# A change to a kernel

A Trainium2 kernel in raw Bass. Each change is traced through the code before it is run; then its result is given, and at the end why.

## The inputs

From the reference program:

~~~python
kernel_name = 'mk_vit_tower_d1_tok_img512_r4_bef040'
~~~

The reference program's inputs, by name, type and shape:

~~~text
x: float32 [128, 3, 224, 224]
L0_tok_W: float32 [128, 2352]
L0_tok_b: float32 [128]
L0_tok_class_token: float32 [1, 128]
L0_tok_pos_embed: float32 [65, 128]
L0_attn_W_ih: float32 [512, 128]
L0_attn_W_hh: float32 [512, 128]
L0_attn_b_ih: float32 [512]
L0_attn_b_hh: float32 [512]
L0_ffn_router_w: float32 [16, 128]
L0_ffn_router_b: float32 [16]
L0_ffn_w1: float32 [16, 512, 128]
L0_ffn_b1: float32 [16, 512]
L0_ffn_w2: float32 [16, 128, 512]
L0_ffn_b2: float32 [16, 128]
~~~

## The kernel

This version passes the check below. Parts that the changes do not touch are left out, as marked.

~~~python
from contextlib import ExitStack
import numpy as np
import concourse.bass as bass
from concourse import mybir
P = 128
B, C, IMG, GRID, HID = 128, 3, 224, 8, 128
PATCH = IMG // GRID
IN_D = C * PATCH * PATCH
T = GRID * GRID + 1
# ... lines 10 to 16 stand in the diff
HALVES = 2
ROWS = HALVES * P
CAP = TOKENS + ROWS
TILES_B = (2 * TOKENS - E) // ROWS + E
ROW = HID + 2
EPS = 1e-5
W_SCALE = 1024.0
G_SCALE = 256.0
E_SCALE = 256.0
PIECE = 256
PIECES = E * 2 * FF // PIECE
UG = 8
# ... lines 29 to 37 stand in the diff
C_ID, C_TRI, C_ONE, C_IOTA, C_EBASE, C_TOK, C_BSC, C_POW, C_J = np.cumsum([0, P, P, P, UG * E, E, T, 4, 1]).tolist()
C_END = C_J + 1
def constants():
    c = np.zeros((P, C_END), np.float32)
    c[:, C_ID:C_TRI] = np.eye(P)
    c[:, C_TRI:C_ONE] = np.triu(np.ones((P, P)), 1)
    c[:, C_ONE:C_IOTA] = 1.0
    c[:, C_IOTA:C_EBASE] = np.tile(np.arange(E) - E, UG)
# ... lines 46 to 49 left out
    c[:, C_J] = ROWS * np.arange(P)
    return c
def tower(nc, x, w, w_rest, cls, pos, w_ih, w_hh, b_ih, b_hh, rw, rb, we, b1, b2, const, out):
    F32, F16, I32 = mybir.dt.float32, mybir.dt.float16, mybir.dt.int32
    ALU, ACT, AX = mybir.AluOpType, mybir.ActivationFunctionType, mybir.AxisListType
    ctx = ExitStack()
    with ctx:
        def sb(name, shape, dt=F32):
            return ctx.enter_context(nc.sbuf_tensor(name, shape, dt))
        def sem(name):
            return ctx.enter_context(nc.semaphore(name))
# ... lines 61 to 67 stand in the diff
        xraw = [patches[:, i] for i in range(NX)]
        xhi = [sb(f"xhi{i}", [P, KS, P], F16) for i in range(2)]
        xlo = [sb(f"xlo{i}", [P, KS, P], F16) for i in range(2)]
        ws = sb("ws", [P, KC + 1 - KS, HID])
        whi = sb("whi", [P, KS, HID], F16)
        wlo = sb("wlo", [P, KS, HID], F16)
        posr = sb("posr", [P, NPOS, HID])
        lbias = sb("lbias", [HID, 3, 4])
        rws = sb("rws", [HID, E])
        rbs = sb("rbs", [P, UG, E])
        ex_hi = sb("ex_hi", [P, E, 2, FF], F16)
        ex_lo = sb("ex_lo", [P, E, 2, FF], F16)
        ex_raw = sb("ex_raw", [P, 4, PIECE])
        late = ex_lo[:, E // 2:E, :, :].rearrange("p e m f -> p (e m f)").bitcast(F32)
        ws_raw = late[:, 0:KS * HID].rearrange("p (a b) -> p a b", a=KS)
        wih = late[:, KS * HID:(KS + 4) * HID].rearrange("p (a b) -> p a b", a=4)
        whh = late[:, (KS + 4) * HID:(KS + 8) * HID].rearrange("p (a b) -> p a b", a=4)
# ... lines 85 to 90 left out
        shift2 = sb("shift2", [P, 2])
        xn = sb("xn", [P, 2, HID])
        xT_hi = sb("xT_hi", [HID, 2, B], F16)
        xT_lo = sb("xT_lo", [HID, 2, B], F16)
        wih_hi = sb("wih_hi", [HID, 4, HID], F16)
# ... lines 96 to 111 stand in the diff
        top = sb("top", [P, 2, T])
        below = sb("below", [P, UG, E])
        cand = sb("cand", [P, UG, E])
        rest = sb("rest", [P, UG, E])
        oh = sb("oh", [P, 2, UG, E])
        own = sb("own", [P, 2, UG, E])
        mask16 = sb("mask16", [P, UG, E], F16)
        rank = sb("rank", [P, UG, E])
        second = sb("second", [P, UG])
# ... lines 121 to 123 left out
        count = sb("count", [P, E])
        slotf = sb("slotf", [P, 2, UG])
        slot_own = sb("slot_own", [P, 4, 2, UG], I32)
        tabs = sb("tabs", [P, 10, E])
        tab1 = sb("tab1", [P, 3])
        diagonals = sb("diagonals", [P, 2, TILES_B])
        tabi = sb("tabi", [1, 2, TILES_B], I32)
        padi = sb("padi", [1, E], I32)
        pad = sb("pad", [P, HALVES, ROW])
# ... lines 133 to 137 left out
        xt = [part(HALVES * ROW).rearrange("p (a w) -> p a w", a=HALVES) for _ in range(4)]
        dsti = [part(HALVES).bitcast(I32) for _ in range(NO)]
        tabj = part(2 * TILES_B).rearrange("p (a j) -> p a j", a=2)
        yo = [part(HALVES * HID).rearrange("p (a h) -> p a h", a=HALVES) for _ in range(NO)]
        xTs = [part(ROWS).bitcast(F16) for _ in range(2)]
        hhi = [part(FC * ROWS // 2).bitcast(F16) for _ in range(4)]
        hlo = [part(FC * ROWS // 2).bitcast(F16) for _ in range(4)]
        b2r = part(4 * HID).rearrange("p (a h) -> p a h", a=4)
        bk = [patches[:, i, 0:2 * CT, :] for i in range(NX)]
        bank = [ctx.enter_context(nc.psum_tensor(f"bank{i}", [P, 512], F32)) for i in range(8)]
        ps_tok = bank[0:2]
# ... lines 149 to 155 stand in the diff
        const_in = sem("const_in")
        w_in, ws_in = sem("w_in"), sem("ws_in")
        ones_in = sem("ones_in")
# ... lines 159 to 162 left out
        hi_done, lo_done, tok_done = sem("hi_done"), sem("lo_done"), sem("tok_done")
        h0_done, xn_done = sem("h0_done"), sem("xn_done")
        st1, st2, moments = sem("st1"), sem("st2"), sem("moments")
# ... lines 166 to 179 stand in the diff
        ex_hi_done, ex_lo_done = sem("ex_hi_done"), sem("ex_lo_done")
        plan, plan_diagonals = sem("plan"), sem("plan_diagonals")
        plan_ps, plan_done = sem("plan_ps"), sem("plan_done")
        pad_rows = sem("pad_rows")
# ... lines 184 to 190 stand in the diff
        y_out = [sem(f"y_out{i}") for i in range(NO)]
        bk_in = [sem(f"bk_in{i}") for i in range(NX)]
        under, exp_done, gate_done = sem("under"), sem("exp_done"), sem("gate_done")
# ... lines 194 to 200 stand in the diff
        def slots_a(eng, step, last=LAST_SLOT):
            for n in range(-5, last + 1):
                step(n)
        def slots_b(eng, step):
            for n in range(-3, TILES_B + 3):
                step(n)
# ... lines 207 to 221 stand in the diff
                first = ready(place(t)[0]) + 1
                if first > n:
                    n, room = first, 1
                if room == 0:
                    n, room = n + 1, (2 if n % 2 else 1) if t >= STARTS[4] else 1
# ... lines 227 to 229 left out
        def through(eng, s, t):
            eng.wait_ge(s, (t + 1))
# ... lines 232 to 236 left out
        def rows_of(region, row):
            return region[bass.ds(row, ROWS), :].rearrange("(p a) w -> p a w", a=HALVES)
        def rows_sent(eng, t):
            eng.wait_ge(sent_done[t % NP], (t // NP + 1) * 32)
# ... lines 241 to 244 left out
        def _(sp):
            def load_patches(t):
                q = (t - 1) % NX
                row = (t - 1) * IN_D
                sp.dma_start(xraw[q][:, 0:KC, :],
                             x[bass.ds(row, KC * P), :].rearrange("(p c) b -> p c b", c=KC)
                             ).then_inc(x_in[q], 16)
                sp.dma_start(xraw[q][0:KREST, KC, :], x[bass.ds(row + KC * P, KREST), :]
# ... lines 253 to 255 left out
            for dst, src in ((wih[:, :, :], w_ih), (whh[:, :, :], w_hh), (cst[:, :], const),
# ... lines 257 to 293 left out
            def step_b(n):
                j = n + 3
                if 0 <= j <= TILES_B - 1:
# ... lines 297 to 300 left out
                    sp.dma_start(xt[j % 4], rows_of(sent, row)).then_inc(xt_in[j % 4], 16)
                j = n + 1
                if 0 <= j <= TILES_B - 1:
# ... lines 304 to 306 left out
                    sp.dma_start(b2r[:, j % 4, :],
                                 b2[bass.ds(e, 1), :].rearrange("a h -> (a h)").partition_broadcast(P)
                                 ).then_inc(b2_in[j % 4], 16)
            slots_b(sp, step_b)
            for q in range(NO):
                sp.wait_ge(y_out[q], 16 * HALVES * len(range(q, TILES_B, NO)))
# ... lines 313 to 321 left out
            for m in range(steps):
                sp.wait_ge(add_b, (m + 1) * CT)
                sp.dma_start(out[:, m * CT:(m + 1) * CT, :], h1[:, m * CT:(m + 1) * CT, :]).then_inc(out_done, 16)
# ... lines 325 to 328 left out
        def _(act):
            act.dma_start(ws[:, 0:KC - KS, :], w[:, KS:KC, :]).then_inc(w_in, 16)
            act.dma_start(ws[0:KBIAS + 1, KC - KS, :], w_rest).then_inc(w_in, 16)
            act.dma_start(ws_raw, w[:, 0:KS, :]).then_inc(ws_in, 16)
            act.wait_ge(setup_dve, 1)
            act.activation(tc[:, 0:1], c2[:, 0:1], ACT.Tanh)
            act.wait_ge(w_in, 32)
            act.activation(ws[:, 0:KC - KS, :], ws[:, 0:KC - KS, :], ACT.Copy, scale=W_SCALE)
            act.activation(ws[0:KBIAS + 1, KC - KS, :], ws[0:KBIAS + 1, KC - KS, :], ACT.Copy,
                           scale=W_SCALE).then_inc(setup_act, 1)
            act.wait_ge(ws_in, 16)
            act.activation(whi[:, :, :], ws_raw, ACT.Copy, scale=W_SCALE).then_inc(setup_act, 1)
            def split(t, a, b):
                q, r = (t - 1) % NX, (t - 1) % 2
                return act.activation(xhi[r][:, a:b, :], xraw[q][:, a:b, :], ACT.Copy)
            def recurrent_weights():
# ... lines 345 to 351 stand in the diff
                if 0 <= n <= T - 1:
                    through(act, gates_ps, n)
# ... lines 354 to 360 stand in the diff
                t = n - 2
                if 0 <= t <= T - 1:
                    through(act, yT_ps, t)
                    if t >= 2:
                        through(act, logit_ps, t - 2)
                    act.activation(ynT[:, t % 2, :], ps_T[:, P:2 * P], ACT.Copy).then_inc(yT_done, 1)
                t = n + 4
                halved = 1 <= t <= T - 1
                if halved:
                    patches_in(act, t)
                    if t > 2:
                        act.wait_ge(tok_done, (t - 2))
# ... lines 373 to 379 stand in the diff
                    recurrent_weights()
# ... lines 381 to 390 stand in the diff
                    through(act, xT_ps, t)
# ... lines 392 to 404 stand in the diff
                    piece = ex_raw[:, n % 4, :]
                    act.activation(flat_hi[:, bass.ds(n * PIECE, PIECE)], piece, ACT.Copy, scale=E_SCALE)
                    act.activation(piece, piece, ACT.Copy, scale=E_SCALE).then_inc(ex_hi_done, 1)
# ... lines 408 to 411 left out
            for e in range(1, E, 2):
                row = act.value_load(padi[0:1, e:e + 1], min_val=0, max_val=E * CAP - ROWS)
                act.dma_start(rows_of(sent, row), pad[:, :, :]).then_inc(pads_act, 16)
            act.wait_ge(plan_done, 1)
            def gelu(n, half, e):
                act.wait_ge(up_ps, 2 * n + half + 1)
                up = ps_up(n, half)
                for i in range(2):
                    cols = slice(i * ROWS, (i + 1) * ROWS)
                    last = act.activation(up[:, cols], up[:, cols], ACT.Gelu,
                                          bias=b1s[:, bass.ds(e * FC + 2 * half + i, 1)], scale=1.0 / E_SCALE)
                last.then_inc(gelu_done, 1)
            def round_off(n, half):
# ... lines 425 to 427 left out
                act.activation(hhi[n % 4][:, half * 512:(half + 1) * 512], ps_up(n, half)[:, :],
                               ACT.Copy).then_inc(hhi_done, 1)
            def step_b(n):
                if 0 <= n <= TILES_B - 1:
                    e = act.value_load(tabi[0:1, 0, n:n + 1], min_val=0, max_val=E - 1)
                    gelu(n, 0, e)
                if 0 <= n - 1 <= TILES_B - 1:
                    round_off(n - 1, 1)
                if 0 <= n <= TILES_B - 1:
# ... lines 437 to 440 left out
            act.activation(lg[:, :, :], lg[:, :, :], ACT.Exp)
            act.activation(top[:, 1, :], top[:, 1, :], ACT.Exp).then_inc(exp_done, 1)
        @block.vector
        def _(dve):
# ... lines 445 to 451 stand in the diff
            dve.wait_ge(setup_dve, 1)
            dve.memset(pad[:, :, HID:HID + 1], NO_ROW)
            dve.wait_ge(setup_act, 2)
            dve.scalar_tensor_tensor(wlo[:, :, :].rearrange("p a b -> p (a b)"), ws_raw.rearrange("p a b -> p (a b)"),
                                     W_SCALE, whi[:, :, :].rearrange("p a b -> p (a b)"), ALU.mult,
                                     ALU.subtract).then_inc(setup_dve, 1)
            def constants_in():
                dve.wait_ge(first_in, 16 * N_FIRST)
                dve.tensor_copy(count[:, :], cst[:, C_EBASE:C_TOK])
                dve.tensor_copy(tag[:, :, 0], cst[:, C_TOK:C_BSC])
                dve.tensor_tensor(lbias[:, 2, :], lbias[:, 0, :], lbias[:, 1, :], ALU.add).then_inc(setup_dve, 1)
                dve.wait_ge(setup_dve, 3)
                dve.tensor_tensor(lbias[:, 2, :], lbias[:, 2, :], cst[:, C_BSC:C_POW], ALU.mult).then_inc(setup_dve, 1)
                dve.wait_ge(setup_act, 3)
                dve.scalar_tensor_tensor(wih_lo[:, :, :].rearrange("p a b -> p (a b)"),
                                         wih.rearrange("p a b -> p (a b)"), G_SCALE,
                                         wih_hi[:, :, :].rearrange("p a b -> p (a b)"), ALU.mult,
                                         ALU.subtract).then_inc(setup_dve, 1)
                dve.scalar_tensor_tensor(whh_lo[:, :, :].rearrange("p a b -> p (a b)"),
                                         whh.rearrange("p a b -> p (a b)"), 0.5 * G_SCALE,
                                         whh_hi[:, :, :].rearrange("p a b -> p (a b)"), ALU.mult,
                                         ALU.subtract).then_inc(setup_dve, 1)
            def step(n):
                t = n + 1
                if 0 <= t <= T - 1:
# ... lines 477 to 485 stand in the diff
                    src0 = h0[:, t0 % 4, :]
                    dve.wait_ge(pos_in[t0 % NPOS], (t0 // NPOS + 1) * 16)
                    if t0 == 0:
                        dve.wait_ge(first_in, 16 * N_FIRST)
                        dve.tensor_tensor(src0, h0[:, 3, :], posr[:, 0, :], ALU.mult).then_inc(h0_done, 1)
                    else:
                        dve.wait_ge(tok_done, t0)
                        dve.scalar_tensor_tensor(src0, ps_tok[t0 % 2][:, 0:HID], 1.0 / W_SCALE,
                                                 posr[:, t0 % NPOS, :], ALU.mult, ALU.mult).then_inc(h0_done, 1)
                if post:
                    through(dve, h_ps, t1)
                    src1 = h1[:, t1, :]
                    dve.scalar_tensor_tensor(src1, ps_h[:, 0:P], 0.5, h0[:, t1 % 4, :], ALU.mult,
                                             ALU.add).then_inc(h1_done, 1)
                if pre:
                    through(dve, h0_done, t0)
# ... lines 502 to 505 left out
                if pre:
                    through(dve, st1, t0)
# ... lines 508 to 512 left out
                if both:
                    ins.then_inc(moments, 1)
                    dve.wait_ge(moments, normed(n))
# ... lines 516 to 541 stand in the diff
                    dve.tensor_scalar(xn[:, t0 % 2, :], src0, mv[:, 0, 0:1], rstd[:, 0:1], ALU.subtract,
# ... lines 543 to 568 stand in the diff
                    self.L = lg[:, t0:t0 + m, :]
                    self.D, self.K, self.L2, self.iota = (
                        a[:, 0:m, :] for a in (below, cand, rest, cst[:, C_IOTA:C_EBASE].rearrange(
                            "p (t e) -> p t e", e=E)))
                    self.OH = [oh[:, k, 0:m, :] for k in range(2)]
                    self.most = [top[:, k, t0:t0 + m] for k in range(2)]
                    self.which = (tag[:, t0:t0 + m, 1], second[:, 0:m])
                def by(self, ins):
                    ins.then_inc(r_dve, 1)
                    self.count += 1
                def seen(self):
                    dve.wait_ge(r_dve, self.g * R + self.count)
                def wide(self, row):
                    return row.unsqueeze(2).to_broadcast([P, self.m, E])
                def find(self, k, q):
                    self.by(dve.tensor_reduce(self.most[k], q, AX.X, ALU.max))
                    self.seen()
                    self.by(dve.tensor_tensor(self.D, q, self.wide(self.most[k]), ALU.subtract))
# ... lines 587 to 593 stand in the diff
                    self.seen()
            def lines(a):
                return a.rearrange("p t e -> p (t e)")
            def route_logits(g, t0, m):
# ... lines 598 to 617 stand in the diff
                r = Group(g, t0, m, R_MASK)
                dve.wait_ge(r_rank, (g + 1))
                r.by(dve.tensor_tensor(rank[:, 0:m, :], ps_rank[:, 0:m * E].rearrange("p (t e) -> p t e", e=E),
                                       count[:, :].unsqueeze(1).to_broadcast([P, m, E]), ALU.add))
                r.seen()
                r.by(dve.tensor_tensor(count[:, :], count[:, :], ps_rank[:, m * E:(m + 1) * E], ALU.add))
                r.by(dve.tensor_tensor(own[:, :, 0:m, :], rank[:, 0:m, :].unsqueeze(1).to_broadcast([P, 2, m, E]),
                                       oh[:, :, 0:m, :], ALU.mult))
                r.seen()
                if g >= 1:
                    dve.wait_ge(ids_done, g)
                r.by(dve.tensor_reduce(slotf[:, :, 0:m], own[:, :, 0:m, :], AX.X, ALU.add))
                assert r.count == R
# ... lines 631 to 635 left out
            def seen():
                dve.wait_ge(plan, done[0])
            dve.wait_ge(r_dve, R * GROUPS)
            dve.tensor_copy(padi[:, :], count[0:1, :]).then_inc(pad_rows, 1)
            by(dve.tensor_tensor(tabs[:, 0, :], count[:, :], cst[:, C_EBASE:C_TOK], ALU.subtract))
            seen()
            whole = [tabs[:, k, :].bitcast(I32) for k in (1, 2)]
            shift = ROWS.bit_length() - 1
            by(dve.tensor_scalar(whole[0], tabs[:, 0, :], float(ROWS - 1), None, ALU.add))
            seen()
            by(dve.tensor_scalar(whole[1], whole[0], shift, shift, ALU.logical_shift_right, ALU.logical_shift_left))
            seen()
            by(dve.tensor_copy(tabs[:, 3, :], whole[1]))
            seen()
            length, row = tabs[:, 3, :], 3
            for k in (1, 2, 4, 8):
                by(dve.tensor_tensor(tabs[:, row + 1, k:E], tabs[:, row, k:E], tabs[:, row, 0:E - k], ALU.add))
                by(dve.tensor_copy(tabs[:, row + 1, 0:k], tabs[:, row, 0:k]))
                seen()
                row += 1
            ends, over, over_length = tabs[:, row, :], tabs[:, row + 1, :], tabs[:, row + 2, :]
            start, expert, before = cst[:, C_J:C_END], tab1[:, 0:1], tab1[:, 1:2]
            by(dve.tensor_scalar(over, ends, start, None, ALU.is_le))
            seen()
            by(dve.tensor_tensor(over_length, over, length, ALU.mult))
            by(dve.tensor_reduce(expert, over, AX.X, ALU.add))
            seen()
            by(dve.tensor_reduce(before, over_length, AX.X, ALU.add))
            seen()
            by(dve.tensor_tensor(tab1[:, 2:3], start, before, ALU.subtract))
            seen()
            for k, column in enumerate((expert, tab1[:, 2:3])):
                dve.tensor_scalar(diagonals[:, k, :], cst[:, C_ID:C_ID + TILES_B], column, None,
                                  ALU.mult).then_inc(plan_diagonals, 1)
            dve.wait_ge(plan_ps, 1)
            by(dve.tensor_copy(tabj[:, :, :].rearrange("p a j -> p (a j)"), ps_rank[:, 0:2 * TILES_B]))
            seen()
            by(dve.tensor_scalar(tabi[:, 0, :], tabj[0:1, 0, :], float(E - 1), None, ALU.min))
            by(dve.scalar_tensor_tensor(tabj[0:1, 1, :], tabj[0:1, 0, :], float(CAP), tabj[0:1, 1, :], ALU.mult,
                                        ALU.add))
            seen()
            dve.tensor_scalar(tabi[:, 1, :], tabj[0:1, 1, :], float(E * CAP), None, ALU.min).then_inc(plan_done, 1)
            dve.tensor_scalar(tabj[:, 0, :], tabj[:, 0, :], float(E - 1), -float(E), ALU.min,
                              ALU.add).then_inc(plan_done, 1)
            dve.wait_ge(plan_done, 2)
            def remainder(n, half):
                dve.wait_ge(hhi_done, 2 * n + half + 1)
                cols = slice(half * 512, (half + 1) * 512)
                dve.tensor_tensor(hlo[n % 4][:, cols], ps_up(n, half)[:, :], hhi[n % 4][:, cols],
                                  ALU.subtract).then_inc(hlo_done, 1)
            def step_b(n):
                j = n + 1
                if 0 <= j <= TILES_B - 1:
# ... lines 689 to 695 stand in the diff
                    dve.wait_ge(b2_in[j % 4], (j // 4 + 1) * 16)
                    if j >= NO:
                        dve.wait_ge(y_out[j % NO], j // NO * 16 * HALVES)
                    dve.scalar_tensor_tensor(yo[j % NO], ps_down[j % 2][:, 0:HALVES * HID].rearrange(
# ... lines 700 to 705 stand in the diff
                if 0 <= n <= TILES_B - 1:
                    dve.wait_ge(xt_in[n % 4], (n // 4 + 1) * 16)
                    if n >= NO:
                        dve.wait_ge(y_out[n % NO], n // NO * 16 * HALVES)
                    dve.scalar_tensor_tensor(dsti[n % NO], xt[n % 4][:, :, HID + 1], tabj[:, 0, n:n + 1],
                                             xt[n % 4][:, :, HID], ALU.not_equal, ALU.add).then_inc(dst_done, 1)
                if 0 <= j <= TILES_B - 1:
                    remainder(j, 1)
                if n == TILES_B // 2:
                    below_most()
            def below_most():
                dve.tensor_tensor(lg[:, :, :], lg[:, :, :], top[:, 0, :].unsqueeze(2).to_broadcast([P, T, E]),
                                  ALU.subtract).then_inc(under, 1)
                dve.tensor_tensor(top[:, 1, :], top[:, 1, :], top[:, 0, :], ALU.subtract).then_inc(under, 1)
            slots_b(dve, step_b)
            dve.wait_ge(exp_done, 1)
            dve.tensor_reduce(total[:, :], lg[:, :, :], AX.X, ALU.add).then_inc(gate_done, 1)
# ... lines 723 to 725 left out
            dve.tensor_tensor(gates[:, 1, :], top[:, 1, :], gates[:, 0, :], ALU.mult).then_inc(gate_done, 1)
            dve.wait_ge(gate_done, 3)
            for m in range(T // CT):
                q = m % NX
                dve.wait_ge(bk_in[q], 16 * (m // NX + 1))
                for k, s in ((0, add_a), (1, add_b)):
                    for i in range(CT):
# ... lines 733 to 735 left out
                        dve.scalar_tensor_tensor(h1[:, t, :], bk[q][:, 2 * i + k, :], gates[:, k, t:t + 1],
                                                 h1[:, t, :], ALU.mult, ALU.add).then_inc(s, 1)
        @block.gpsimd
# ... lines 739 to 744 stand in the diff
                    if n - 1 >= 1:
                        through(pool, yn_done, n - 2)
# ... lines 747 to 781 stand in the diff
                            pay[:, t % NP, :], None, bounds_check=E * CAP - 1, oob_is_err=False
                        ).then_inc(sent_done[t % NP], 16)
            slots_a(pool, step, max(sends))
            pool.wait_ge(plan_done, 1)
            for n in range(TILES_B):
                through(pool, dst_done, n)
                through(pool, y_done, n)
                for k in range(HALVES):
                    pool.indirect_dma_start(back, bass.IndirectOffsetOnAxis(ap=dsti[n % NO][:, k:k + 1], axis=0),
# ... lines 791 to 793 left out
        def _(pe):
            pe.wait_ge(setup_act, 1)
            ident = cst[:, C_ID:C_TRI]
            def project(t, a, b):
                bank_of, q, r = ps_tok[t % 2][:, 0:HID], (t - 1) % NX, (t - 1) % 2
                for c in range(a, b):
                    if c < KS:
                        parts = [(l[r][:, c, :], w_[:, c, :]) for l, w_ in ((xhi, whi), (xhi, wlo), (xlo, whi))]
                    else:
                        rows = slice(0, P if c < KC else KBIAS + 1)
                        parts = [(xraw[q][rows, c, :], ws[rows, c - KS, :])]
                    for k, (l, w_) in enumerate(parts):
                        last = pe.matmul(bank_of, l, w_, start=(c == KS and k == 0), stop=(c == KS - 1 and k == 2))
                return last
            def step(n):
                if 0 <= n <= T - 1:
                    if n >= 1:
                        through(pe, h_hi_done, n - 1)
                    here = ps_gate[n % 2]
                    for g in range(4):
                        for w_ in (whh_hi, whh_lo):
                            pe.matmul(here[:, g * B:(g + 1) * B], w_[:, g, :], h2_hi[:, (n - 1) % 2, :],
                                      start=False, stop=False, skip_group_check=True)
                    if n >= 1:
                        through(pe, h_lo_done, n - 1)
                    for g in range(4):
                        last = pe.matmul(here[:, g * B:(g + 1) * B], whh_hi[:, g, :], h2_lo[:, (n - 1) % 2, :],
                                         start=False, stop=True, skip_group_check=True)
                    last.then_inc(gates_ps, 1)
                t = n - 1
                if 0 <= t <= T - 1:
                    through(pe, h_done, t)
                    if t >= 1:
                        through(pe, h1_done, t - 1)
                    pe.transpose(ps_h[:, 0:P], h2[:, t % 2, :], ident).then_inc(h_ps, 1)
                t = n - 2
                if 0 <= t <= T - 1:
                    through(pe, yn_done, t)
                    if 0 <= t + 3 <= T - 1:
# ... lines 833 to 839 stand in the diff
                    if t >= 2:
                        through(pe, gates_done, t - 2)
                    for g in range(4):
                        for k, (w_, r) in enumerate(((wih_hi, xT_hi), (wih_hi, xT_lo), (wih_lo, xT_hi))):
                            pe.matmul(ps_gate[t % 2][:, g * B:(g + 1) * B], w_[:, g, :], r[:, t % 2, :],
                                      start=(g == 0 and k == 0), stop=False, skip_group_check=True)
                for g in range(GROUPS):
                    if ready(g) == n:
                        m = SIZES[g]
                        pe.wait_ge(r_dve, g * R + R_MASK)
                        pe.matmul(ps_rank[:, 0:m * E], tri16[:, :], mask16[:, 0:m, :], start=True, stop=False,
                                  skip_group_check=True)
                        for k in range(1, m + 1):
                            last = pe.matmul(ps_rank[:, k * E:(m + 1) * E], ones16[:, :], mask16[:, 0:m + 1 - k, :],
                                             start=False, stop=(k == m), skip_group_check=True)
                        last.then_inc(r_rank, 1)
                t = n + 3
                if 1 <= t <= T - 1:
                    for k in {1: (1, 2), 2: ()}.get(t, (t,)):
# ... lines 859 to 861 left out
                        project(k, KS, KC + 1)
# ... lines 863 to 866 left out
                    project(t, 0, KS).then_inc(tok_done, 1)
                t = n + 2
                if 0 <= t <= T - 1:
# ... lines 870 to 876 left out
                    pe.transpose(ps_T[:, 0:P], xn[:, t % 2, :], ident).then_inc(xT_ps, 1)
                t = n - 2
                if 0 <= t <= T - 1:
                    through(pe, yT_done, t)
# ... lines 881 to 889 stand in the diff
            pe.matmul(ps_rank[:, 0:2 * TILES_B], cst[:, C_ONE:C_IOTA],
                      diagonals[:, :, :].rearrange("p a j -> p (a j)"), start=True, stop=True).then_inc(plan_ps, 1)
            pe.wait_ge(plan_done, 1)
            pe.wait_ge(ex_lo_done, PIECES)
# ... lines 894 to 896 left out
            def step_b(n):
                j = n + 1
                if 0 <= j <= TILES_B - 1:
                    pe.wait_ge(xt_in[j % 4], (j // 4 + 1) * 16)
# ... lines 901 to 910 stand in the diff
                    e = pe.snap(expert[n % 4], min_val=0, max_val=E - 1)
                    through(pe, in_done, n)
                    x_hi, x_lo = xTs[n % 2][:, 0:ROWS], xTs[n % 2][:, ROWS:2 * ROWS]
                    for half in range(2):
                        if n >= 2:
                            pe.wait_ge(hlo_done, 2 * (n - 2) + half + 1)
                        for i in range(2):
                            c = 2 * half + i
                            for k, (w_, r) in enumerate(((ex_hi, x_hi), (ex_hi, x_lo), (ex_lo, x_hi))):
                                w1 = w_[:, bass.ds(e, 1), 0, c * P:(c + 1) * P].rearrange("p a f -> p (a f)")
                                last = pe.matmul(ps_up(n, half)[:, i * ROWS:(i + 1) * ROWS], w1, r,
                                                 start=(k == 0), stop=(k == 2))
                        last.then_inc(up_ps, 1)
                j = n - 2
                if 0 <= j <= TILES_B - 1:
# ... lines 926 to 929 left out
                    for c in range(FC):
                        for k, (h_, w_) in enumerate(((hhi, ex_hi), (hlo, ex_hi), (hhi, ex_lo))):
                            w2 = w_[:, bass.ds(e, 1), 1, c * HID:(c + 1) * HID].rearrange("p a f -> p (a f)")
                            for a in range(HALVES):
                                h = h_[j % 4][:, c * ROWS + a * P:c * ROWS + (a + 1) * P]
                                last = pe.matmul(ps_down[j % 2][:, a * HID:(a + 1) * HID], h, w2,
                                                 start=(c == 0 and k == 0 and a == 0), stop=(c == FC - 1 and k == 2),
                                                 skip_group_check=True)
                    last.then_inc(down_ps, 1)
            slots_b(pe, step_b)
def kernel(**inputs):
# ... lines 941 to 945 left out
    x = a["x"].reshape(B, C, GRID, PATCH, GRID, PATCH).transpose(2, 4, 1, 3, 5, 0)
# ... lines 947 to 974 left out
~~~

## The check

Each version is built for the chip and then run in the instruction-level simulator with its race detector on. The run must end, and the outputs must be finite and agree with the reference within bounds. A version can fail by a data race, a semaphore race, a deadlock, NaN or inf, wrong values, a read of memory that it has not written, or a refusal by the build. The simulator fills memory that was never written with NaN and refuses most reads of bytes that still belong to an earlier tile.

## Change 1, to the kernel above

~~~diff
--- before.py
+++ after.py
@@ -10,7 +10,7 @@
 KC = IN_D // P
 KREST = IN_D - KC * P
 KBIAS = 64
-KS = 11
+KS = 8
 E, FF = 16, 512
 FC = FF // P
 TOKENS = T * B
@@ -29,9 +29,7 @@
 SIZES = [8] * 5 + [4] * 5 + [3, 2]
 NX = 4
 NPOS = 4
-NY = 8
-NP = 18
-PACK = 4
+NP = 24
 NO_ROW = float(1 << 20)
 CT = 5
 NO = 8
@@ -61,7 +59,6 @@
         sent = nc.dram_tensor("sent", [E * CAP + ROWS, ROW], F32, kind="Internal").ap()
         back = nc.dram_tensor("back", [2 * TOKENS, HID], F32, kind="Internal").ap()
         cst = sb("cst", [P, C_END])
-        ident16 = sb("ident16", [P, P], F16)
         tri16 = sb("tri16", [P, P], F16)
         ones16 = sb("ones16", [P, P], F16)
         patches = sb("patches", [P, NX, KC + 1, P])
@@ -96,16 +93,15 @@
         wih_lo = sb("wih_lo", [HID, 4, HID], F16)
         whh_hi = sb("whh_hi", [HID, 4, HID], F16)
         whh_lo = sb("whh_lo", [HID, 4, HID], F16)
-        gate = sb("gate", [HID, 4, B])
-        c2 = sb("c2", [HID, B])
-        ca = sb("ca", [HID, B])
-        cb = sb("cb", [HID, B])
+        gate = sb("gate", [HID, 5, B])
+        GATE_AT = (1, 0, 4, 2)
+        c2 = gate[:, 3, :]
+        cab = sb("cab", [HID, 2, B])
         tc = sb("tc", [HID, B])
         h2 = sb("h2", [HID, 2, B])
         h2_hi = sb("h2_hi", [HID, 2, B], F16)
         h2_lo = sb("h2_lo", [HID, 2, B], F16)
         h1 = sb("h1", [P, T, HID])
-        yn = sb("yn", [P, NY, HID])
         ynT = sb("ynT", [HID, 2, B])
         pay = sb("pay", [P, NP, ROW])
         lg = sb("lg", [P, T, E])
@@ -149,7 +145,9 @@
         ps_gate = bank[2:4]
         ps_T, ps_h, ps_logit, ps_rank = bank[4:8]
         ps_down = bank[0:2]
-        ps_in = [b[:, 0:ROWS].bitcast(F16) for b in bank[6:8]]
+        def ps_logits(g, a, b):
+            return ps_logit[:, (g % 2 * UG + a) * E:(g % 2 * UG + b) * E]
+        ps_in = [b[:, 0:ROWS] for b in bank[6:8]]
         def ps_up(n, half):
             return bank[2 + 2 * (n % 2) + half]
         first_in = sem("first_in")
@@ -166,14 +164,13 @@
         veps_done, rstd_done, shift_done = sem("veps_done"), sem("rstd_done"), sem("shift_done")
         xT_ps, xT_hi_done, xT_lo_done = sem("xT_ps"), sem("xT_hi_done"), sem("xT_lo_done")
         gates_ps, gates_done = sem("gates_ps"), sem("gates_done")
-        ca_done, cb_done, c_done = sem("ca_done"), sem("cb_done"), sem("c_done")
+        cab_done, c_done = sem("cab_done"), sem("c_done")
         tc_done, h_hi_done, h_done, h_lo_done = sem("tc_done"), sem("h_hi_done"), sem("h_done"), sem("h_lo_done")
         h_ps, h1_done = sem("h_ps"), sem("h1_done")
         yn_done = sem("yn_done")
-        pay_hi, pay_lo = sem("pay_hi"), sem("pay_lo")
         yT_ps, yT_done = sem("yT_ps"), sem("yT_done")
         logit_ps = sem("logit_ps")
-        r_dve, r_rank = sem("r_dve"), sem("r_rank")
+        r_logits, r_dve, r_rank = sem("r_logits"), sem("r_dve"), sem("r_rank")
         ids_done = sem("ids_done")
         sent_done = [sem(f"sent_done{i}") for i in range(NP)]
         ex_in = [sem(f"ex_in{i}") for i in range(4)]
@@ -184,7 +181,7 @@
         pads_sp, pads_act = sem("pads_sp"), sem("pads_act")
         xt_in = [sem(f"xt_in{i}") for i in range(4)]
         b2_in = [sem(f"b2_in{i}") for i in range(4)]
-        in_ps, in_done = sem("in_ps"), sem("in_done")
+        in_ps, in_hi, in_done = sem("in_ps"), sem("in_hi"), sem("in_done")
         up_ps, gelu_done, hhi_done, hlo_done = sem("up_ps"), sem("gelu_done"), sem("hhi_done"), sem("hlo_done")
         down_ps, y_done = sem("down_ps"), sem("y_done")
         tagged, dst_done = sem("tagged"), sem("dst_done")
@@ -194,7 +191,7 @@
         add_a, add_b = sem("add_a"), sem("add_b")
         out_done = sem("out_done")
         N_FIRST, N_CONST = 6, 3
-        R_MASK, R = 13, 17
+        R_MASK, R = 12, 16
         GROUPS = len(SIZES)
         STARTS = np.cumsum([0] + SIZES).tolist()
         LAST_SLOT = T - 1 + 6
@@ -207,15 +204,12 @@
         def place(t):
             g = max(i for i in range(GROUPS) if STARTS[i] <= t)
             return g, t - STARTS[g]
-        def group_starting(n):
-            for g in range(GROUPS):
-                if STARTS[g + 1] - 1 + 3 == n:
-                    return g, STARTS[g], SIZES[g]
-            return None
         def quick(g):
             return SIZES[g] < UG
+        def starting(g):
+            return STARTS[g + 1] - 1 + 3
         def ready(g):
-            return STARTS[g + 1] - 1 + 3 + (1 if quick(g) else 3)
+            return starting(g) + (2 if quick(g) else 4)
         def send_slots():
             slots, n, room = {}, 0, 0
             for t in range(T):
@@ -345,7 +339,6 @@
                 act.wait_ge(first_in, 16 * N_FIRST)
                 act.activation(wih_hi[:, :, :], wih, ACT.Copy, scale=G_SCALE)
                 act.activation(whh_hi[:, :, :], whh, ACT.Copy, scale=0.5 * G_SCALE)
-                act.activation(ident16[:, :], cst[:, C_ID:C_TRI], ACT.Copy)
                 act.activation(tri16[:, :], cst[:, C_TRI:C_ONE], ACT.Copy)
                 act.activation(ones16[:, :], cst[:, C_ONE:C_IOTA], ACT.Copy).then_inc(setup_act, 1)
             def step(n):
@@ -354,7 +347,7 @@
                     if n == 0:
                         act.wait_ge(setup_dve, 4)
                     for g in range(4):
-                        last = act.activation(gate[:, g, :], ps_gate[n % 2][:, g * B:(g + 1) * B], ACT.Tanh,
+                        last = act.activation(gate[:, GATE_AT[g], :], ps_gate[n % 2][:, g * B:(g + 1) * B], ACT.Tanh,
                                               bias=lbias[:, 2, g:g + 1],
                                               scale=(1.0 if g == 2 else 0.5) / G_SCALE)
                     last.then_inc(gates_done, 1)
@@ -373,7 +366,7 @@
                     split(t, 0, KS // 2)
                 if 0 <= n <= T - 1:
                     through(act, c_done, n)
-                    act.activation(tc[:, :], c2[:, :], ACT.Tanh, scale=0.5).then_inc(tc_done, 1)
+                    act.activation(tc[:, :], c2, ACT.Tanh, scale=0.5).then_inc(tc_done, 1)
                 if halved:
                     split(t, KS // 2, KS).then_inc(hi_done, 1)
                 if n == -3:
@@ -381,10 +374,9 @@
                 t = n - 1
                 if 0 <= t <= T - 1:
                     through(act, shift_done, t)
-                    if t >= NY:
-                        through(act, pay_lo, t - NY)
-                        through(act, yT_ps, t - NY)
-                    act.activation(yn[:, t % NY, :], h1[:, t, :], ACT.Identity, bias=shift2[:, t % 2:t % 2 + 1],
+                    if t >= NP:
+                        rows_sent(act, t - NP)
+                    act.activation(pay[:, t % NP, 0:HID], h1[:, t, :], ACT.Identity, bias=shift2[:, t % 2:t % 2 + 1],
                                    scale=rstd[:, 1:2]).then_inc(yn_done, 1)
                 t = n + 2
                 if 0 <= t <= T - 1:
@@ -392,13 +384,6 @@
                     if t >= 2:
                         through(act, gates_ps, t - 2)
                     act.activation(xT_hi[:, t % 2, :], ps_T[:, 0:P], ACT.Copy).then_inc(xT_hi_done, 1)
-                t = n - 2
-                if 0 <= t <= T - 1:
-                    if t >= NP:
-                        rows_sent(act, t - NP)
-                    through(act, yn_done, t)
-                    act.activation(pay[:, t % NP, 0:HID].bitcast(F16)[:, 0:HID], yn[:, t % NY, :],
-                                   ACT.Copy).then_inc(pay_hi, 1)
                 if 0 <= n <= PIECES - 1:
                     act.wait_ge(ex_in[n % 4], (n // 4 + 1) * 16)
                     flat_hi = ex_hi[:, :, :, :].rearrange("p e m f -> p (e m f)")
@@ -445,7 +430,7 @@
             for q in range(NX):
                 dve.memset(xraw[q][KBIAS // 2:KBIAS, KC, :], 0.0)
                 dve.memset(xraw[q][KBIAS:KBIAS + 1, KC, :], 1.0).then_inc(ones_in, 1)
-            dve.memset(c2[:, :], 0.0)
+            dve.memset(c2, 0.0)
             dve.memset(h2_hi[:, 1, :], 0.0)
             dve.memset(h2_lo[:, 1, :], 0.0)
             dve.memset(pad[:, :, :], 0.0).then_inc(setup_dve, 1)
@@ -477,9 +462,9 @@
                     through(dve, xT_hi_done, t)
                     dve.tensor_tensor(xT_lo[:, t % 2, :], ps_T[:, 0:P], xT_hi[:, t % 2, :],
                                       ALU.subtract).then_inc(xT_lo_done, 1)
-                at = group_starting(n)
-                if at:
-                    route_logits(*at)
+                for g in range(GROUPS):
+                    if starting(g) == n:
+                        route_logits(g, STARTS[g], SIZES[g])
                 t0, t1 = n + 2, n - 1
                 pre, post = 0 <= t0 <= T - 1, 0 <= t1 <= T - 1
                 if pre:
@@ -516,26 +501,15 @@
                     dve.tensor_scalar(veps[:, both], mv[:, both, 1], EPS, None, ALU.add).then_inc(veps_done, 1)
                 if 0 <= n <= T - 1:
                     through(dve, gates_done, n)
-                    dve.scalar_tensor_tensor(ca[:, :], gate[:, 1, :], 1.0, c2[:, :], ALU.add,
-                                             ALU.mult).then_inc(ca_done, 1)
-                    dve.scalar_tensor_tensor(cb[:, :], gate[:, 0, :], 1.0, gate[:, 2, :], ALU.add,
-                                             ALU.mult).then_inc(cb_done, 1)
+                    dve.scalar_tensor_tensor(cab[:, :, :], gate[:, 0:2, :], 1.0, gate[:, 3:5, :], ALU.add,
+                                             ALU.mult).then_inc(cab_done, 1)
+                    through(dve, cab_done, n)
+                    dve.scalar_tensor_tensor(c2, cab[:, 0, :], 0.5, cab[:, 1, :], ALU.mult, ALU.add).then_inc(c_done, 1)
                 if both:
                     dve.wait_ge(rstd_done, normed(n))
                 if post:
                     dve.scalar_tensor_tensor(shift2[:, t1 % 2:t1 % 2 + 1], mv[:, 1, 0:1], -1.0, rstd[:, 1:2], ALU.mult,
                                              ALU.mult).then_inc(shift_done, 1)
-                if 0 <= n <= T - 1:
-                    through(dve, cb_done, n)
-                    through(dve, ca_done, n)
-                    dve.scalar_tensor_tensor(c2[:, :], ca[:, :], 0.5, cb[:, :], ALU.mult, ALU.add).then_inc(c_done, 1)
-                if at:
-                    route_first(*at)
-                    if quick(at[0]):
-                        route_second(*at)
-                before = group_starting(n - 1)
-                if before and not quick(before[0]):
-                    route_second(*before)
                 if pre:
                     if t0 >= 2:
                         through(dve, xT_ps, t0 - 2)
@@ -543,26 +517,32 @@
                                       ALU.mult).then_inc(xn_done, 1)
                 if 0 <= n <= T - 1:
                     through(dve, tc_done, n)
-                    dve.scalar_tensor_tensor(h2_hi[:, n % 2, :], gate[:, 3, :], 1.0, tc[:, :], ALU.add,
+                    dve.scalar_tensor_tensor(h2_hi[:, n % 2, :], gate[:, 2, :], 1.0, tc[:, :], ALU.add,
                                              ALU.mult).then_inc(h_hi_done, 1)
-                    dve.scalar_tensor_tensor(h2[:, n % 2, :], gate[:, 3, :], 1.0, tc[:, :], ALU.add,
+                    dve.scalar_tensor_tensor(h2[:, n % 2, :], gate[:, 2, :], 1.0, tc[:, :], ALU.add,
                                              ALU.mult).then_inc(h_done, 1)
+                    through(dve, h_hi_done, n)
+                    through(dve, h_done, n)
+                    dve.tensor_tensor(h2_lo[:, n % 2, :], h2[:, n % 2, :], h2_hi[:, n % 2, :],
+                                      ALU.subtract).then_inc(h_lo_done, 1)
                 t = n + 4
                 if 1 <= t <= T - 1:
                     q, r = (t - 1) % NX, (t - 1) % 2
                     dve.wait_ge(hi_done, t)
                     dve.tensor_tensor(xlo[r][:, :, :], xraw[q][:, 0:KS, :], xhi[r][:, :, :],
                                       ALU.subtract).then_inc(lo_done, 1)
-                if 0 <= n <= T - 1:
-                    through(dve, h_hi_done, n)
-                    through(dve, h_done, n)
-                    dve.tensor_tensor(h2_lo[:, n % 2, :], h2[:, n % 2, :], h2_hi[:, n % 2, :],
-                                      ALU.subtract).then_inc(h_lo_done, 1)
                 if n == -3:
                     constants_in()
                 for g in range(GROUPS):
                     if ready(g) == n:
                         route_slots(g, STARTS[g], SIZES[g])
+                for g in range(GROUPS):
+                    pieces = (route_first, route_first_mask, route_second, route_second_mask)
+                    if quick(g) and 0 <= n - starting(g) <= 1:
+                        for route in pieces[2 * (n - starting(g)):2 * (n - starting(g)) + 2]:
+                            route(g, STARTS[g], SIZES[g])
+                    elif not quick(g) and 0 <= n - starting(g) <= 3:
+                        pieces[n - starting(g)](g, STARTS[g], SIZES[g])
             class Group:
                 def __init__(self, g, t0, m, count):
                     self.g, self.m, self.count = g, m, count
@@ -587,7 +567,7 @@
                     self.seen()
                     self.by(dve.scalar_tensor_tensor(lines(self.K), lines(self.D), 0.0, lines(self.iota),
                                                      ALU.is_ge, ALU.mult))
-                    self.seen()
+                def mask(self, k):
                     self.by(dve.tensor_reduce(self.which[k], self.K, AX.X, ALU.min))
                     self.seen()
                     self.by(dve.tensor_tensor(self.OH[k], self.iota, self.wide(self.which[k]), ALU.is_equal))
@@ -598,20 +578,27 @@
                 dve.wait_ge(logit_ps, (t0 + m))
                 if g == 0:
                     dve.wait_ge(const_in, 16 * N_CONST)
-                else:
-                    dve.wait_ge(r_dve, g * R)
-                dve.tensor_tensor(lg[:, t0:t0 + m, :], ps_logit[:, 0:m * E].rearrange("p (t e) -> p t e", e=E),
-                                  rbs[:, 0:m, :], ALU.add).then_inc(r_dve, 1)
+                dve.tensor_tensor(lg[:, t0:t0 + m, :], ps_logits(g, 0, m).rearrange("p (t e) -> p t e", e=E),
+                                  rbs[:, 0:m, :], ALU.add).then_inc(r_logits, 1)
             def route_first(g, t0, m):
-                r = Group(g, t0, m, 1)
+                r = Group(g, t0, m, 0)
+                through(dve, r_logits, g)
+                if g >= 1:
+                    r.seen()
+                r.find(0, r.L)
+            def route_first_mask(g, t0, m):
+                r = Group(g, t0, m, 3)
                 r.seen()
-                r.find(0, r.L)
+                r.mask(0)
                 r.by(dve.scalar_tensor_tensor(lines(r.L2), lines(r.OH[0]), -1e30, lines(r.L), ALU.mult, ALU.add))
-                assert r.count == 7
             def route_second(g, t0, m):
-                r = Group(g, t0, m, 7)
+                r = Group(g, t0, m, 6)
                 r.seen()
                 r.find(1, r.L2)
+            def route_second_mask(g, t0, m):
+                r = Group(g, t0, m, 9)
+                r.seen()
+                r.mask(1)
                 r.by(dve.tensor_tensor(mask16[:, 0:m, :], r.OH[0], r.OH[1], ALU.add))
                 assert r.count == R_MASK
             def route_slots(g, t0, m):
@@ -689,7 +676,7 @@
                     through(dve, in_ps, j)
                     if j >= 2:
                         dve.wait_ge(up_ps, 2 * (j - 2) + 2)
-                    dve.tensor_copy(xTs[j % 2], ps_in[j % 2]).then_inc(in_done, 1)
+                    dve.tensor_copy(xTs[j % 2][:, 0:ROWS], ps_in[j % 2]).then_inc(in_hi, 1)
                 j = n - 3
                 if 0 <= j <= TILES_B - 1:
                     through(dve, down_ps, j)
@@ -700,6 +687,11 @@
                                                  "p (a h) -> p a h", a=HALVES), 1.0 / E_SCALE,
                                              b2r[:, j % 4, :].unsqueeze(1).to_broadcast([P, HALVES, HID]), ALU.mult,
                                              ALU.add).then_inc(y_done, 1)
+                j = n + 1
+                if 0 <= j <= TILES_B - 1:
+                    through(dve, in_hi, j)
+                    dve.tensor_tensor(xTs[j % 2][:, ROWS:2 * ROWS], ps_in[j % 2], xTs[j % 2][:, 0:ROWS],
+                                      ALU.subtract).then_inc(in_done, 1)
                 j = n - 1
                 if 0 <= j <= TILES_B - 1:
                     remainder(j, 0)
@@ -739,6 +731,14 @@
         def _(pool):
             sends = send_slots()
             def step(n):
+                piece = n - 1
+                if 0 <= piece <= PIECES - 1:
+                    through(pool, ex_hi_done, piece)
+                    flat_hi = ex_hi[:, :, :, :].rearrange("p e m f -> p (e m f)")
+                    flat_lo = ex_lo[:, :, :, :].rearrange("p e m f -> p (e m f)")
+                    here = bass.ds(piece * PIECE, PIECE)
+                    pool.tensor_tensor(flat_lo[:, here], ex_raw[:, piece % 4, :], flat_hi[:, here],
+                                       ALU.subtract).then_inc(ex_lo_done, 1)
                 both = norms(n)
                 if both:
                     pool.wait_ge(veps_done, normed(n))
@@ -747,35 +747,24 @@
                     pool.tensor_tensor(rstd[:, both], veps[:, both],
                                        cst[:, C_POW:C_POW + 1].to_broadcast([P, both.stop - both.start]),
                                        ALU.pow).then_inc(rstd_done, 1)
-                piece = n - 1
-                if 0 <= piece <= PIECES - 1:
-                    through(pool, ex_hi_done, piece)
-                    flat_hi = ex_hi[:, :, :, :].rearrange("p e m f -> p (e m f)")
-                    flat_lo = ex_lo[:, :, :, :].rearrange("p e m f -> p (e m f)")
-                    here = bass.ds(piece * PIECE, PIECE)
-                    pool.tensor_tensor(flat_lo[:, here], ex_raw[:, piece % 4, :], flat_hi[:, here],
-                                       ALU.subtract).then_inc(ex_lo_done, 1)
-                t = n - PACK
-                if 0 <= t <= T - 1:
-                    halves = pay[:, t % NP, 0:HID].bitcast(F16)
-                    through(pool, pay_hi, t)
-                    pool.tensor_tensor(halves[:, HID:2 * HID], yn[:, t % NY, :], halves[:, 0:HID],
-                                       ALU.subtract).then_inc(pay_lo, 1)
                 for g in range(GROUPS):
                     if ready(g) + 1 == n:
                         pool.wait_ge(r_dve, (g + 1) * R)
                         if g >= 4:
                             for k in range(STARTS[g - 4], STARTS[g - 3]):
                                 rows_sent(pool, k)
-                        m = SIZES[g]
+                        m, a = SIZES[g], STARTS[g] % NP
                         pool.tensor_copy(slot_own[:, g % 4, :, 0:m], slotf[:, :, 0:m]).then_inc(ids_done, 1)
+                        for k in range(STARTS[g], STARTS[g + 1]):
+                            if k >= NP:
+                                rows_sent(pool, k - NP)
+                        pool.tensor_copy(pay[:, a:a + m, HID:ROW], tag[:, STARTS[g]:STARTS[g + 1], :]
+                                         ).then_inc(tagged, 1)
                 for t in sends.get(n, ()):
                     g, col = place(t)
-                    pool.tensor_copy(pay[:, t % NP, HID:ROW].bitcast(I32),
-                                     tag[:, t, :].bitcast(I32)).then_inc(tagged, 1)
                     pool.wait_ge(ids_done, (g + 1))
-                    through(pool, tagged, t)
-                    through(pool, pay_lo, t)
+                    through(pool, tagged, g)
+                    through(pool, yn_done, t)
                     for k in range(2):
                         pool.indirect_dma_start(
                             sent, bass.IndirectOffsetOnAxis(ap=slot_own[:, g % 4, k, col:col + 1], axis=0),
@@ -833,7 +822,7 @@
                         through(pe, xT_lo_done, t + 3)
                     if t >= 1:
                         through(pe, yT_done, t - 1)
-                    pe.transpose(ps_T[:, P:2 * P], yn[:, t % NY, :], ident).then_inc(yT_ps, 1)
+                    pe.transpose(ps_T[:, P:2 * P], pay[:, t % NP, 0:HID], ident).then_inc(yT_ps, 1)
                 t = n + 1
                 if 0 <= t <= T - 1:
                     through(pe, xT_lo_done, t)
@@ -881,9 +870,9 @@
                     g, col = place(t)
                     if t == 0:
                         pe.wait_ge(const_in, 16 * N_CONST)
-                    elif col == 0:
-                        pe.wait_ge(r_dve, (g - 1) * R + 1)
-                    pe.matmul(ps_logit[:, col * E:(col + 1) * E], ynT[:, t % 2, :], rws[:, :], start=True,
+                    elif col == 0 and g >= 2:
+                        through(pe, r_logits, g - 2)
+                    pe.matmul(ps_logits(g, col, col + 1), ynT[:, t % 2, :], rws[:, :], start=True,
                               stop=True).then_inc(logit_ps, 1)
             slots_a(pe, step)
             pe.wait_ge(plan_diagonals, 2)
@@ -901,10 +890,7 @@
                     if j >= 2:
                         through(pe, in_done, j - 2)
                     for a in range(HALVES):
-                        parts = xt[j % 4][:, a, 0:HID].bitcast(F16)
-                        for k in range(2):
-                            last = pe.transpose(ps_in[j % 2][:, k * ROWS + a * P:k * ROWS + (a + 1) * P],
-                                                parts[:, k * P:(k + 1) * P], ident16[:, :])
+                        last = pe.transpose(ps_in[j % 2][:, a * P:(a + 1) * P], xt[j % 4][:, a, 0:HID], ident)
                     last.then_inc(in_ps, 1)
                 if 0 <= n <= TILES_B - 1:
                     pe.reg_load(expert[n % 4], tabi[0:1, 0, n:n + 1])
~~~

### Trace

1. The hunks in the diff's order.
- KS 11 to 8: ws, whi, wlo, xhi, xlo, ws_raw.
- NY and PACK go, NP 18 to 24: pay, sent_done. ident16 goes.
- gate becomes five planes, with c2 as plane 3; ca and cb become cab; yn goes.
- ps_logits splits bank 6 in two by group parity; ps_in becomes fp32.
- Semaphores: cab_done, r_logits and in_hi are new; pay_hi, pay_lo, ca_done and cb_done go. R_MASK is 12, R is 16.
- starting and ready change.
- ACT writes gate by GATE_AT and writes yn into pay.
- DVE: fused cab, earlier h2_lo, routing in four pieces, xTs made by a copy and a subtract.
- Pool: the piece moves ahead of rstd, and tags are copied per group.
- PE: transposes from pay, the logit wait uses r_logits, fp32 transposes in phase B.

2. KS. KC = 2352 // 128 = 18. ws has 11 planes, and late needs (8 + 8) * 128 = 2048 of its 4096 floats. project starts at c = 8 and stops at c = 7, k = 2, with `project(k, KS, KC + 1)` first. The split is 0:4 and 4:8. Sizes: ws grows 1536 B, xhi and xlo shrink 3072 B, whi and wlo shrink 1536 B, yn frees 4096 B, pay grows 3120 B, ident16 frees 256 B. The total falls. The body of `part` is left out.

3. Do the gate planes pair up? GATE_AT = (1, 0, 4, 2) puts i at 1, f at 0, g at 4, o at 2. `gate[:, 0:2, :]` plus 1 times `gate[:, 3:5, :]` gives (f+1)*c2 and (i+1)*g. c2 then takes 0.5*cab0 + cab1 after `through(dve, cab_done, n)`, and o is read at plane 2. The next c2 write comes after tc_done(n) in DVE order. ACT rewrites gate only after gates_ps(n+1), which needs h_lo_done(n). c2 is zeroed before setup_dve reaches 1. The arithmetic holds.

4. Routing counts. find makes 3 increments, mask makes 2, and L2 or mask16 makes 1, so the bases are 0, 3, 6, 9 and the end is 12 = R_MASK. route_slots adds rank, count, own and slotf: 16 = R.
Starting slots are 10, 18, 26, 34, 42, 46, 50, 54, 58, 62, 65, 67. Ready slots are 14, 22, 30, 38, 46, 48, 52, 56, 60, 64, 67, 69. Can group 5 start before group 4 has finished? Both meet at slot 46, where the route_slots loop is written before the pieces loop. Groups 10 and 11 at slot 67 are the same. The last ready slot, 69, is inside LAST_SLOT = 70.

5. pay as a ring of 24. STARTS % 24 is 0, 8, 16, 0, 8, 16, 20, 0, 4, 8, 12, 15. The largest end is 20 + 4 = 24, so no copy wraps. ACT writes t = 24 in slot 25 after rows_sent(0), and token 0 is sent in slot 15. Token 15 goes in slot 30 and its place is reused in slot 40. Token 32 goes at slot 47 and is reused in slot 57. Pool's tag copy for group 3 in slot 39 waits for tokens 0 to 7, sent by slot 22. No cycle forms. PE's earlier read of the place is ordered by the yT_ps wait that ACT passed long before. Sends wait for tagged(g), ids_done and yn_done(t), which cover all 130 columns. slot_own still waits for the sends of group g-4.

6. Pool's piece n-1 waits for ex_hi_done from ACT slot n-1, whose waits on PE and DVE lie in slot n-1 or earlier. Pool touches only SBUF here, as its lack of PSUM access demands.

7. Phase B. xTs holds 512 fp16: the copy fills 0:256, the subtract 256:512 after in_hi(j). PE reads after in_done(n), and it reuses ps_in[j % 2] after in_done(j-2). The copy waits up_ps 2*(j-2)+2. Each fp32 transpose has an fp32 identity and output. Banks 6 and 7 change hands after plan_done.

8. ps_logits: both halves lie in bank 6. DVE's route_logits(g) reads one half while PE's next group writes the other. The Trainium skill, "PSUM — Partial Sum Buffer", says a TensorE write and a VectorE read of one bank and quadrant collide even in disjoint columns. The old wait `pe.wait_ge(r_dve, (g - 1) * R + 1)` kept the previous group's read ahead of the write. The new `through(pe, r_logits, g - 2)` covers only the same half. Does something else order the other half?

9. First trip, slot 10. DVE reads group 0 early in its step. PE's matmul of t = 8 is last in its slot, after `pe.transpose(ps_T[:, 0:P], xn[:, t % 2, :], ident)` for t = 12. The wait for xn sits in omitted lines, but the transposed data needs xn_done(12), which DVE makes after route_logits(0) in the same slot. VectorE is a strict FIFO, so that read is behind it. This cover exists while n + 2 <= 64. Group 4 at slot 42 has xn(44); group 9 at slot 62 has xn(64).

10. Slot 65, group 10. DVE waits logit_ps >= 63, met by t = 62 in PE slot 64, then reads bank 6 columns 0:48. PE in slot 65 has no gates and no xn (t would be 67). Its waits, apart from yT_done(62), which yT_done(63) covers:
- h_done(64) and h1_done(63), both from DVE slot 64;
- yn_done(63), from ACT slot 64, fed by shift_done(63) of DVE slot 64;
- yT_done(63), from ACT slot 65, whose copy stands before `through(act, shift_done, t)` for t = 64.
Then `place(63)` is (11, 0), and the wait is r_logits for group 9, value 10. The matmul writes columns 128:144 of bank 6. route_logits(10) is the 11th increment, and nothing on this path reaches it. Nor does logit_ps >= 63 hold DVE back or forward with respect to the 64th matmul.

11. Does time separate them anyway? After h_done(64) DVE still has h2_lo and route_slots(9), about five dependent operations, before the read. PE after h_done(64) has a transpose of h, a transpose of pay, ACT's copy and then the matmul. The two chains are of like length, so overlap is plausible. Token 64 in slot 66 needs shift_done(64), issued after the read in slot 65, so it is ordered. Group 11 has no later writer before plan.

12. Does the surrounding code treat one bank as one resource? PE waits xT_lo_done(t+3) before it writes the yT half of ps_T, though that half is not what DVE reads. It guards the bank, as slot 65 no longer does.

13. Weighing. Gate planes, routing counts, the pay ring and phase B close. The one open place is bank 6 in slot 65: PE's logit write for token 63 against DVE's read of group 10, with the ordering wait removed and the xn chain ended at slot 62. The forecast is a PSUM bank conflict reported as a data race; doubt remains over whether the detector judges banks by order or by actual overlap.

Verdict before the run: it fails with a data race (chance of passing: 36 in 100).

### Result

The version failed with a data race.

~~~text
PsumBankConflict: PSUM bank conflict (core 0): PE WRITE(bank6) and the earlier DVE READ(bank6) both use PSUM bank 6, partitions 0-31, and nothing orders them: the earlier instruction is DVE instruction #1228 and engine PE is only synchronized with DVE instructions through #1222.
Prior Instruction I-10932 : DVE TensorTensor wait:S[logit_ps]>=63 out=[dt.float32@lg_set+960:[[1040, 128], [1, 48]]] in=[dt.float32@bank6_set:[[512, 128], [1, 48]], dt.float32@rbs_set:[[128, 128], [1, 48]]] op=AluOpType.add  update:S[r_logits]++1
Current Instruction I-19327 :  PE Matmult wait:S[r_logits]>=10 out=[dt.float32@bank6_set+128:[[512, 128], [1, 16]]] in=[dt.float32@rws_set:[[16, 128], [1, 16]], dt.float32@ynT_set+128:[[256, 128], [1, 128]]] start_tensor_calc=True stop_tensor_calc=True tile_size=(128, 128) tile_position=(0, 0)  update:S[logit_ps]++1
~~~

## Trying a fix

Step 10 found it. I-19327 is token 63's logit matmul: its `S[r_logits]>=10` covers group 9's read, while I-10932, DVE #1228, is group 10's read, the 11th increment; PE is synchronized through #1222. Repair `through(pe, r_logits, g - 2)`: both halves share bank 6, so the preceding group's read must be awaited.

~~~diff
--- before.py
+++ after.py
@@ -871,6 +871,6 @@
                     if t == 0:
                         pe.wait_ge(const_in, 16 * N_CONST)
-                    elif col == 0 and g >= 2:
-                        through(pe, r_logits, g - 2)
+                    elif col == 0:
+                        through(pe, r_logits, g - 1)
                     pe.matmul(ps_logits(g, col, col + 1), ynT[:, t % 2, :], rws[:, :], start=True,
                               stop=True).then_inc(logit_ps, 1)
~~~

For group 11 PE now waits for 11, the increment of group 10's read; the same line covers every group's first logit. No cycle forms: that read waits for logits that PE wrote one slot earlier and stands before DVE's later waits of the slot. Space and increments stay as they were. The main risk is a second fault hidden in the last slots, the plan or phase B, whose printed waits appear to hold. Chance of passing: 84 in 100.

The patched version passed the check.

The run confirms that awaiting the preceding group's read is enough for the check; the patched version was not run on a chip. The patch cures the fault. It rules out the overlap of one group's read with the next group's first logits, which the shared bank does not allow, so the two halves remain without that use. The forecast's "every group's first logit" is too wide: group 0 takes the `t == 0` branch and waits for `const_in`. No other printed place needs mending.

## Why change 1 failed

The rule that decides the case is in the Trainium skill, "PSUM — Partial Sum Buffer": a TensorE write and a VectorE read of one bank and quadrant that happen at the same time collide even at disjoint columns. Before the change, `pe.wait_ge(r_dve, (g - 1) * R + 1)` ordered each group's first logit behind the previous group's read. A chip would be harmed whenever the two overlap; the chip case is not run.

The trace in hindsight. Step 10 decided it, and it holds: the message shows its wait value and its column offset. Step 9 rightly explains why the earlier groups escape, though it leans on an unseen xn wait.

Step 11's "about five dependent operations" agrees with the gap between the two DVE instruction numbers, if the earlier one is the `h_done` of token 64. The open doubt of step 13 is settled: the detector objects to missing order and asks for no shown overlap in time. Whether the two accesses really overlap stays not run.

The patched version passed, which bears out the step's choice of the missing wait. The send slots in step 5 rest on `send_slots`, which is partly left out.

To carry over. When a PSUM buffer is double-buffered by column halves inside one bank, in the same quadrants, and its wait is relaxed by one group, check each write against the other half's read, above all in the last slots, where ordering borrowed from pipeline stages that have ended is gone.
